# A change to a kernel

A Trainium2 kernel in raw Bass. Each change is traced through the code before it is run; then its result is given, and at the end why.

## The inputs

From the reference program:

~~~python
kernel_name = 'mk_perceiver_d1_seqx_r2_f1a7f1'
~~~

The reference program's inputs, by name, type and shape:

~~~text
x: float32 [2, 512, 512]
ctx_1024: float32 [2, 8192, 512]
_lenS2: int32 [2]
L0_xattn_W: float32 [512, 512]
L0_xattn_b: float32 [512]
L0_attn_W_attn: float32 [512, 1536]
L0_attn_W_proj: float32 [512, 512]
L0_ffn_norm_gamma: float32 [512]
L0_ffn_slot_norm_gamma: float32 [512]
L0_ffn_slot_embeds: float32 [8, 256, 512]
L0_ffn_w1: float32 [8, 512, 2048]
L0_ffn_b1: float32 [8, 2048]
L0_ffn_w2: float32 [8, 2048, 512]
L0_ffn_b2: float32 [8, 512]
~~~

## The kernel

This version passes the check below. Parts that the changes do not touch are left out, as marked.

~~~python
from contextlib import ExitStack
import concourse.bass as bass
from concourse import mybir
ALU = mybir.AluOpType
ACT = mybir.ActivationFunctionType
AX = mybir.AxisListType
F32 = mybir.dt.float32
F16 = mybir.dt.float16
BF16 = mybir.dt.bfloat16
I32 = mybir.dt.int32
P = 128
D = 512
DC = D // P
B = 2
NQ = 512
QT = NQ // P
T = B * QT
NK = 8192
KT = NK // P
CT = 4
KC = KT // CT
H = 16
HD = D // H
E = 8
ES = 256
M = E * ES
# ... lines 27 to 29 left out
UP = 32.0
DOWN = 1.0 / (UP * UP)
EXP_UP = 7.0
NEG = -1e13
EPS = 1e-5
MASKED = -1e30
C_ID = 0
C_ONE = C_ID + P
C_SET = C_ONE + P
# ... lines 39 to 41 left out
C_CAUSAL = C_DECAY + QT * P
C_END = C_CAUSAL + P
N_CTX = B * 2 * KC
N_WO, N_WQ, N_WK, N_WV, N_WP = range(N_CTX, N_CTX + 5)
# ... lines 46 to 49 left out
def products_after(n):
    if isinstance(n, int) and n >= N_CTX:
        if n < N_EXP:
            return 4 * N_CTX + SMALL * (n + 1 - N_CTX)
        return 4 * N_CTX + SMALL * 5 + 4 * (n + 1 - N_EXP)
    return 4 * n + 4
def program(nc, x, ctx_stream, square_stream, expert_stream, lens, xattn_b, gamma, slot_gamma,
            slot_embeds, b1, b2, consts, out):
    with ExitStack() as ctx:
        def sb(name, shape, dt):
            return ctx.enter_context(nc.sbuf_tensor(name, shape, dt))
        def sem(name):
            return ctx.enter_context(nc.semaphore(name))
        def dram(name, shape, dt):
            return nc.dram_tensor(name, shape, dt, kind="Internal").ap()
        psum = ctx.enter_context(nc.psum_tensor("psum", [P, 8, 512], F32))
        S = sb("S", [P, KT, 512], F32)
        A = sb("A", [P, 16, 512], F32)
        raw = sb("raw", [P, 2, CT * 512], F32)
        whi = sb("whi", [P, 2, CT, 512], F16)
        wlo = sb("wlo", [P, 2, CT, 512], F16)
        cst = sb("cst", [P, C_END], F32)
        run_max = sb("run_max", [P, 512], F32)
        run_sum = sb("run_sum", [P, 512], F32)
        bcast = sb("bcast", [P, 512], F32)
        diag = sb("diag", [P, 4, P], F32)
        qneg = sb("qneg", [P, 512], F32)
# ... lines 77 to 82 left out
        causal16 = sb("causal16", [P, P], BF16)
        one16 = sb("one16", [P, 2], F16)
        bn6 = sb("bn6", [P, T, 6], F32)
        mean_var = sb("mean_var", [P, T, 2], F32)
# ... lines 87 to 92 stand in the diff
        head_sum = sb("head_sum", [P, 2, QT], F32)
        head_rec = sb("head_rec", [P, 2, QT], F32)
        row_max = sb("row_max", [P, QT], F32)
        row_part = sb("row_part", [P, MC, QT], F32)
# ... lines 97 to 105 left out
        def view(buf, at, n, dt, *dims):
            v = buf[:, at:at + n, :].rearrange("p a b -> p (a b)")
            if dt != F32:
                v = v.bitcast(dt)
            names = "abc"[:len(dims)]
            if len(dims) > 1:
                v = v.rearrange(f"p ({' '.join(names)}) -> p {' '.join(names)}", **dict(zip(names, dims)))
            return v
        def flat(v):
            return v.rearrange("p a n -> p (a n)")
        NH = B * H
        qT = [view(A, 4 * i, 4, F16, DC, T * P) for i in range(2)]
        pp = [[view(A, 8 + 4 * u + 2 * i, 2, F16, CT, 512) for i in range(2)] for u in range(2)]
        resid = view(S, 0, 8, F32, T, 512)
        tT = [view(S, 8 + 4 * i, 4, F16, DC, T * P) for i in range(2)]
        nat = view(S, 16, 8, F32, T, 512)
        q_stack = view(S, 24, 16, F16, B, H, NQ)
        k_stack = view(S, 40, 16, F16, B, H, NQ)
        o_nat = view(S, 56, 8, F32, T, 512)
        v_nat = [view(S, 56 + 4 * i, 4, F16, NH, QT, HD) for i in range(2)]
        y_nat = view(S, 16, 8, F32, QT, NH, HD)
# ... lines 127 to 134 left out
        snT = [view(S, 32 + 8 * i, 8, F16, DC, M) for i in range(2)]
        L = view(S, 48, 16, F32, QT, M)
        se_nat = view(S, 48, 16, F32, M // P, 512)
# ... lines 138 to 151 left out
        o_scratch = dram("o_scratch", [P, QT * 512], F32)
        slots_dram = dram("slots_dram", [E, P, 2, DC, B, ES], F16)
        comb_dram = dram("comb_dram", [E, P, 2, B, 2, NQ], F16)
        raw_loaded = [sem(f"raw_loaded{u}") for u in range(2)]
        split_hi = sem("split_hi")
# ... lines 157 to 163 stand in the diff
        std_ready = sem("std_ready")
        squares_ready = sem("squares_ready")
        z_ready = sem("z_ready")
        rows_ready = sem("rows_ready")
        turned = sem("turned")
        turned_hi = sem("turned_hi")
        turned_lo = sem("turned_lo")
        scores_kept = sem("scores_kept")
        max_kept = sem("max_kept")
        sum_kept = sem("sum_kept")
# ... lines 174 to 185 stand in the diff
        q_stacked = sem("q_stacked")
        k_stacked = sem("k_stacked")
        head_scores = sem("head_scores")
        head_maxed = sem("head_maxed")
# ... lines 190 to 237 left out
        TURN_X, TURN_O, TURN_HN, TURN_Y, TURN_XN, TURN_SN = (T * i for i in range(6))
        ROWS_X, ROWS_HN, ROWS_XN, ROWS_SN = 0, T, 2 * T, 3 * T
        SCORE_BANKS = [(0, [(0, 0), (2, P)]), (1, [(1, 0)]), (2, [(3, 0)])]
        SCORE_COL = {q: n for n, q in enumerate([0, 2, 1, 3])}
        TURN_BANKS = [(3, [(0, 0)]), (4, [(1, 0), (3, 3 * P)]), (5, [(2, 0)])]
        BLOCK_AT = {0: 0, 1: 512, 3: 512 + 3 * P, 2: 1024}
        PROB_AT = {q: q * (q + 1) // 2 * P for q in range(QT)}
        STACKED = 16 * B * (P // HD) ** 2
# ... lines 246 to 274 stand in the diff
            for w, (stack, done, parts) in enumerate(((q_stack, q_stacked, (0, 0, 1, 1)),
                                                      (k_stack, k_stacked, (0, 1, 0, 1)))):
                sp.wait_ge(qkv_lo, T * (w + 1))
                if w:
                    sp.wait_ge(split_lo, N_EXP - 1)
                    load(N_EXP % 2, expert_stream[0])
                for j in range(P // HD):
                    for g, part in enumerate(parts):
                        for b in range(B):
                            sp.dma_start(stack[HD * g:HD * (g + 1), b, j::P // HD, :],
                                         qk[w][part][HD * j:HD * (j + 1), :, b * NQ:(b + 1) * NQ]
                                         ).then_inc(done, 16)
            sp.wait_ge(head_y, NH)
            sp.dma_start(se_nat, slot_embeds.rearrange("(t p) d -> p t d", p=P)).then_inc(se_loaded, 16)
            sp.wait_ge(split_lo, N_EXP)
# ... lines 290 to 299 left out
            def store_combine(g):
                b, mc = divmod(g, MC)
                sp.wait_ge(comb_lo, 4 * (g + 1))
# ... lines 303 to 305 left out
            def store_slots(g):
                b, mc = divmod(g, MC)
                sp.wait_ge(slot_lo, g + 1)
# ... lines 309 to 328 left out
            def expert_loads(e, u, first=False, last=False):
                for s in range(3 if first else 2, 8 if last else 10):
# ... lines 331 to 339 left out
                    if s == 8:
                        if not first:
                            sp.wait_ge(comb_mm, T * e)
# ... lines 343 to 349 left out
            for t in range(T):
                sp.wait_ge(comb_kept, T * (E - 1) + t + 1)
                sp.dma_start(out_rows[:, t, :], resid[:, t, :]).then_inc(stored, 16)
            sp.wait_ge(stored, 16 * T)
        @block.gpsimd
        def _(pool):
            for b in range(B):
                if b:
                    pool.wait_ge(stat_mm, 3 * b)
                nc.gpsimd.memset(run_sum[:, :], 0.0).then_inc(sum_kept, 1)
                with pool.Fori(0, KC) as j:
                    pool.wait_ge(exp_done, KC * b + j + 1)
                    for k in range(CT):
                        tile = 4 * j + k
                        pool.wait_ge(sum_kept, (KT + 1) * b + 1 + tile)
                        nc.gpsimd.tensor_tensor(
                            run_sum[:, :], run_sum[:, :], flat(S[:, bass.ds(tile, 1), :]),
                            ALU.add).then_inc(sum_kept, 1)
                if b == 0:
                    pool.wait_ge(o_ready, QT)
                    pool.dma_start(o_scratch, flat(S[:, KT - QT:KT, :])).then_inc(o_moved, 16)
            with pool.Fori(0, NH // 2) as i:
                for u in range(2):
                    pool.wait_ge(head_hi, 2 * i + u + 1)
                    nc.gpsimd.tensor_tensor(prob_16[u][1], prob_t[u], prob_16[u][0],
                                            ALU.subtract).then_inc(head_lo, 1)
            for g in range(GROUPS):
                pool.wait_ge(slot_hi, g + 1)
                nc.gpsimd.tensor_tensor(slots_16[:, 1, :, :], slots, slots_16[:, 0, :, :],
                                        ALU.subtract).then_inc(slot_lo, 1)
        @block.scalar
        def _(act):
            def hi_part(pair, u):
                n = 2 * pair + u
                act.wait_ge(raw_loaded[u], 16 * pair + 16)
                if not (isinstance(n, int) and n < 2):
# ... lines 386 to 404 stand in the diff
                if b == 0:
                    hi_part(0, 1)
                    hi_part(1, 0)
                with act.Fori(start + (b == 0), start + KC // 2) as i:
                    hi_part(i, 1)
                    hi_part(i + 1, 0)
                def probabilities(i, u):
                    j = 2 * i + u - KC * (2 * b + 1)
                    act.wait_ge(shifted, KC * b + j + 1)
                    act.nop(nofuse=True)
                    s = S[:, bass.ds(CT * j, CT), :]
                    nc.scalar.activation(s, s, ACT.Exp, bias=exp_up[:, 0:1],
                                         scale=DOWN / D ** 0.5).then_inc(exp_done, 1)
                    act.wait_ge(exp_done, KC * b + j + 1)
                    act.wait_ge(products, products_after(2 * i + u - 2))
# ... lines 420 to 434 stand in the diff
                if len(dst.shape) == 3:
                    src = src.rearrange("p (h d) -> p h d", h=H)
# ... lines 437 to 443 stand in the diff
            for t in range(T):
                b, k = divmod(t, QT)
                qkv_high(N_WV, t, v_nat[0][:, b * H:(b + 1) * H, k, :])
                if t == 0:
                    hi_part(N_WP // 2, N_WP % 2)
            def head_exponentials(g, u):
                for n, (bank, tiles) in enumerate(SCORE_BANKS):
# ... lines 451 to 453 left out
                    for q, at in tiles:
                        c, width = SCORE_COL[q], (q + 1) * P
                        last = nc.scalar.activation(
                            prob[u][:, PROB_AT[q]:PROB_AT[q] + width], psum[:, bank, at:at + width], ACT.Exp,
                            bias=head_bias[:, u, c:c + 1], scale=DOWN / HD ** 0.5,
                            accum_out=head_sum[:, u, q:q + 1])
                    last.then_inc(head_exp, 1)
            def head_high(g, u):
# ... lines 462 to 464 left out
                nc.scalar.activation(prob_16[u][0], prob_t[u], ACT.Copy).then_inc(head_hi, 1)
# ... lines 466 to 471 left out
            with act.Fori(2, NH // 2 - 1) as i:
                for u in range(2):
                    head_exponentials(2 * i + u + 1, 1 - u)
                    head_high(2 * i + u, u)
# ... lines 476 to 484 stand in the diff
            for t in range(T):
                act.wait_ge(z_ready, t + 1)
                squares(nat[:, t, :], t)
            nc.scalar.activation(sq_root[:, 0:T], sq_sum[:, 0:T], ACT.Sqrt).then_inc(std_ready, 1)
            act.wait_ge(se_loaded, 16)
            for t in range(M // P):
                squares(se_nat[:, t, :], T + t)
            nc.scalar.activation(sq_root[:, T:], sq_sum[:, T:], ACT.Sqrt).then_inc(std_ready, 1)
# ... lines 493 to 500 stand in the diff
                act.wait_ge(disp_exp, g + 1)
                if g >= 2:
                    act.wait_ge(slot_mm, 4 * (g - 1))
                nc.scalar.activation(disp_16[g % 2][0], disp, ACT.Copy).then_inc(disp_hi, 1)
            def combine_exp(g):
# ... lines 506 to 509 left out
                for q in range(QT):
                    last = nc.scalar.activation(comb[:, q, :], L[:, q, mc * 512:(mc + 1) * 512], ACT.Exp,
                                                bias=row_bias[:, b, q:q + 1],
                                                accum_out=row_sum[:, b, q, mc:mc + 1])
                last.then_inc(comb_exp, 1)
            def combine_high(g):
                if g:
                    act.wait_ge(comb_moved, 32 * g)
                for m in range(4):
                    act.wait_ge(comb_turned, 4 * g + m + 1)
                    nc.scalar.activation(comb_16[0][:, m, :], psum[:, 2 + m % 2, :], ACT.Copy).then_inc(comb_hi, 1)
            def slots_high(g):
# ... lines 522 to 525 left out
                nc.scalar.activation(slots_16[:, 0, :, :], slots, ACT.Copy).then_inc(slot_hi, 1)
            def keep_logits(g, rows):
# ... lines 528 to 531 left out
                for q in rows:
                    act.wait_ge(logit_mm, QT * g + q + 1)
                    nc.scalar.activation(L[:, q, mc * 512:(mc + 1) * 512], psum[:, q % 2, :], ACT.Copy,
                                         scale=DOWN).then_inc(logit_kept, 1)
# ... lines 536 to 558 left out
            def hidden(e, hc, s):
# ... lines 560 to 563 left out
                for k in range(CT):
                    act.wait_ge(products, products_after(N_EXP - 1) + 4 * (8 * e + s) + k + 1)
                    act.nop(nofuse=True)
                    nc.scalar.activation(hid[:, k, :], psum[:, k, :], ACT.Gelu,
                                         bias=b1_cols[:, bass.ds(CT * q + k, 1)], scale=DOWN).then_inc(hid_done, 1)
                act.wait_ge(hid_done, CT * q + CT)
                nc.scalar.activation(hid_16[hc % 2][0], hid, ACT.Copy, scale=UP).then_inc(hid_hi, 1)
            def out_high(e):
# ... lines 572 to 574 left out
                nc.scalar.activation(eo_16[0], eo, ACT.Copy).then_inc(eo_hi, 1)
# ... lines 576 to 601 left out
        def _(dve):
            steps = [0]
            def link(ins):
                steps[0] += 1
                ins.then_inc(dve_step, 1)
                dve.wait_ge(dve_step, steps[0])
            def lo_part(pair, u):
                dve.wait_ge(split_hi, 2 * pair + u + 1)
# ... lines 610 to 631 stand in the diff
                        psum[:, (first + t) % 4, :].rearrange("p (c n) -> p c n", c=DC), scale,
                        hi[:, :, t * P:(t + 1) * P], ALU.mult, ALU.subtract).then_inc(turned_lo, 1)
# ... lines 634 to 648 stand in the diff
                link(nc.vector.tensor_scalar(kmask[:, :], cst[:, C_KPOS:C_KPOS + KT], lens_f[:, b:b + 1],
                                             None, ALU.is_ge))
                if b:
                    dve.wait_ge(o_moved, 16)
                def keep_scores(i, u, k):
                    tile = CT * (2 * i + u - 2 * KC * b) + k
                    dve.wait_ge(products, 4 * (2 * i + u) + k + 1)
                    nc.vector.scalar_tensor_tensor(
                        flat(S[:, bass.ds(tile, 1), :]), qneg[:, :],
                        kmask[:, bass.ds(tile, 1)], psum[:, k, :], ALU.mult, ALU.add).then_inc(scores_kept, 1)
                def keep_maximum(i, u, k):
                    tile = CT * (2 * i + u - 2 * KC * b) + k
                    dve.wait_ge(scores_kept, KT * b + tile + 1)
                    dve.wait_ge(max_kept, (KT + 1) * b + tile + 1)
                    nc.vector.tensor_tensor(run_max[:, :], run_max[:, :], flat(S[:, bass.ds(tile, 1), :]),
                                            ALU.max).then_inc(max_kept, 1)
                nc.vector.memset(run_max[:, :], -3.0e38).then_inc(max_kept, 1)
                start = b * N_CTX // 4
                with dve.Fori(start, start + KC // 2) as i:
                    for u in range(2):
# ... lines 669 to 673 left out
                        keep_maximum(i, u, CT - 1)
                dve.wait_ge(stat_mm, 3 * b + 1)
                link(nc.vector.tensor_reduce(col[:, :], psum[:, 0, :].rearrange("p (a n) -> p a n", a=QT),
                                             AX.X, ALU.max))
# ... lines 678 to 683 stand in the diff
                                            ALU.subtract).then_inc(shifted, 1)
                def p_low(i, u):
                    j = 2 * i + u - KC * (2 * b + 1)
                    dve.wait_ge(p_hi, KC * b + j + 1)
                    nc.vector.tensor_tensor(pp[u][1], S[:, bass.ds(CT * j, CT), :], pp[u][0],
# ... lines 689 to 696 stand in the diff
                    shift(i + 1, 0)
                    p_low(i, 1)
                    lo_part(i + 1, 0)
# ... lines 700 to 703 left out
                lo_part(last, 0)
                dve.wait_ge(stat_mm, 3 * b + 3)
                link(nc.vector.reciprocal(rcol[:, :], psum[:, CT - 1, 0:2 * QT].rearrange("p (a n) -> p a n", n=2)[:, :, 0]))
# ... lines 707 to 727 stand in the diff
                if len(dst.shape) == 3:
                    src = src.rearrange("p (h d) -> p h d", h=H)
# ... lines 730 to 736 stand in the diff
            for t in range(T):
                b, k = divmod(t, QT)
                qkv_low(2, t, *(v_nat[i][:, b * H:(b + 1) * H, k, :] for i in (1, 0)))
                if t == 0:
                    lo_part(N_WP // 2, N_WP % 2)
            def head_maxima(g, u):
                for n, (bank, tiles) in enumerate(SCORE_BANKS):
# ... lines 744 to 751 left out
                    cols = slice(c0, c0 + len(tiles))
                    nc.vector.tensor_scalar(head_bias[:, u, cols], head_max[:, u, cols], -DOWN / HD ** 0.5, EXP_UP,
                                            ALU.mult, ALU.add).then_inc(head_maxed, 1)
# ... lines 755 to 764 left out
            def head_reciprocal(g, u):
                if not isinstance(g, int) or g >= 2:
                    dve.wait_ge(head_kept, g - 1)
                nc.vector.reciprocal(head_rec[:, u, :], head_sum[:, u, :]).then_inc(head_rec_ready, 1)
            def head_keep(g, u):
                dve.wait_ge(head_rec_ready, g + 1)
                dve.wait_ge(head_y, g + 1)
                nc.vector.scalar_tensor_tensor(
                    y_nat[:, :, bass.ds(g, 1), :].rearrange("p q a d -> p (q a) d"),
                    psum[:, 6 + u, 0:QT * HD].rearrange("p (q d) -> p q d", q=QT), 1.0 / UP,
                    head_rec[:, u, :].unsqueeze(2).broadcast_to([P, QT, HD]), ALU.mult, ALU.mult).then_inc(head_kept, 1)
# ... lines 776 to 789 left out
            for g in range(NH - 2, NH):
                head_decay(g, g % 2)
                head_keep(g - 2, g % 2)
# ... lines 793 to 803 stand in the diff
                cols = slice(first, first + n)
                link(nc.vector.tensor_scalar(sq_root[:, cols], sq_root[:, cols], 1e-12, None, ALU.max))
                link(nc.vector.reciprocal(sq_rec[:, cols], sq_root[:, cols]))
                link(nc.vector.tensor_scalar(sq_rec[:, cols], sq_rec[:, cols], D ** 0.5, None, ALU.mult))
                for t in range(n):
# ... lines 809 to 821 stand in the diff
            def disp_maxima(g):
                mc = g % MC
                nc.vector.tensor_reduce(bcast[:, :], L[:, :, mc * 512:(mc + 1) * 512].rearrange("p q n -> p n q"),
# ... lines 825 to 829 left out
            def row_maxima(g):
# ... lines 831 to 833 left out
                if mc == MC - 1:
                    link(nc.vector.tensor_reduce(row_max[:, :], row_part[:, :, :].rearrange("p m q -> p q m"),
                                                 AX.X, ALU.max))
                    nc.vector.tensor_scalar(row_bias[:, b, :], row_max[:, :], -1.0, EXP_UP, ALU.mult,
                                            ALU.add).then_inc(row_biased, 1)
            def disp_subtract(g):
# ... lines 840 to 843 left out
                nc.vector.tensor_tensor(disp, L[:, :, mc * 512:(mc + 1) * 512],
                                        psum[:, 5, :].unsqueeze(1).broadcast_to([P, QT, 512]),
                                        ALU.subtract).then_inc(disp_shift, 1)
# ... lines 847 to 854 left out
            def keep_slots(g, c):
                dve.wait_ge(slot_mm, 4 * g + c + 1)
                nc.vector.tensor_tensor(slots[:, c, :], psum[:, 6 + c % 2, :], qneg[:, :],
                                        ALU.mult).then_inc(slot_kept, 1)
            def combine_low(g):
                for m in range(4):
                    dve.wait_ge(comb_hi, 4 * g + m + 1)
                    nc.vector.tensor_tensor(comb_16[1][:, m, :], psum[:, 2 + m % 2, :], comb_16[0][:, m, :],
                                            ALU.subtract).then_inc(comb_lo, 1)
# ... lines 864 to 905 left out
            def out_low(e):
                dve.wait_ge(eo_hi, e + 1)
                nc.vector.tensor_tensor(eo_16[1], eo, eo_16[0], ALU.subtract).then_inc(eo_lo, 1)
            def keep_combined(e):
                for t in range(T):
                    dve.wait_ge(comb_mm, T * e + t + 1)
                    nc.vector.scalar_tensor_tensor(resid[:, t, :], psum[:, t % 4, :], row_rec[:, t:t + 1],
                                                   resid[:, t, :], ALU.mult, ALU.add).then_inc(comb_kept, 1)
# ... lines 914 to 945 left out
        def _(pe):
            def product(out_, lhs, rhs, start, stop):
                nc.tensor.matmul(out_, lhs[0], rhs[0], start=start, stop=False)
# ... lines 949 to 955 stand in the diff
                    for c in range(DC):
                        last = nc.tensor.transpose(psum[:, (first + t) % 4, c * P:(c + 1) * P], src(t, c), ident)
                    last.then_inc(turned, 1)
            def src_ready(first, t):
                rows = {TURN_X: ROWS_X, TURN_HN: ROWS_HN, TURN_XN: ROWS_XN, TURN_SN: ROWS_SN}
                if first in rows:
                    pe.wait_ge(rows_ready, rows[first] + t + 1)
            def rows_of(buf):
# ... lines 964 to 971 stand in the diff
                    pe.wait_ge(split_lo, 2 * i + u + 1)
                    for k in range(CT):
                        if not (isinstance(j, int) and j == 0):
                            pe.wait_ge(scores_kept, KT * b + CT * (j - 1) + k + 1)
# ... lines 976 to 980 left out
                        last.then_inc(products, 1)
# ... lines 982 to 987 left out
                pe.wait_ge(max_kept, (KT + 1) * (b + 1))
                for q in range(QT):
                    last = nc.tensor.transpose(psum[:, 0, q * P:(q + 1) * P], run_max[:, q * P:(q + 1) * P], ident)
                last.then_inc(stat_mm, 1)
# ... lines 992 to 1011 stand in the diff
                    values(i, 1)
                values(last_pair, 0)
                values(last_pair, 1, last=True)
                pe.wait_ge(sum_kept, (KT + 1) * (b + 1))
                for q in range(QT):
                    done = nc.tensor.matmul(psum[:, CT - 1, 2 * q:2 * q + 2], run_sum[:, q * P:(q + 1) * P], ones[:, 0:2],
                                            start=True, stop=True)
                done.then_inc(stat_mm, 1)
            def project(n, first):
                pe.wait_ge(split_lo, n + 1)
                for t in range(T):
                    pe.wait_ge(turned_lo, first + t + 1)
                    if t >= 4:
                        pe.wait_ge(proj_kept, (T if n == N_WP else 0) + t - 3)
                    for c in range(DC):
# ... lines 1027 to 1045 stand in the diff
                            rhs = [x_[:, c, :] for x_ in w[n % 2]]
                        else:
                            lhs = [x_[:, c, f * P:(f + 1) * P] for x_ in w[n % 2]]
                            rhs = [x_[:, c, b * NQ:(b + 1) * NQ] for x_ in tT]
                        last = product(psum[:, 4 + t % 4, :], lhs, rhs, c == 0, c == DC - 1)
                    last.then_inc(products, 1)
# ... lines 1052 to 1063 left out
            def turn_head(g, u):
# ... lines 1065 to 1067 left out
                for bank, tiles in TURN_BANKS:
                    for k, at in tiles:
                        for q in range(k, QT):
                            a_ = at + (q - k) * P
                            src = PROB_AT[q] + k * P
# ... lines 1073 to 1089 left out
            pe.wait_ge(setup_done, 4)
# ... lines 1091 to 1101 left out
            score_head(NH - 1, 1)
            for g in range(NH - 2, NH):
                turn_head(g, g % 2)
                head_out(g - 2, g % 2)
# ... lines 1106 to 1116 stand in the diff
                    last = nc.tensor.transpose(psum[:, 4, m * P:(m + 1) * P], bcast[:, m * P:(m + 1) * P], ident)
                last.then_inc(max_mm, 1)
            def spread_maxima(g):
                pe.wait_ge(max_diag, g + 1)
# ... lines 1121 to 1252 left out
def kernel(**inputs):
# ... lines 1254 to 1260 left out
    ctx_stream = np.empty((N_CTX, P, CT * 512), ctx.dtype)
# ... lines 1262 to 1268 left out
    square_stream = np.stack([cut(a["L0_xattn_W"].T, 512)]
# ... lines 1270 to 1284 left out
    consts = np.zeros((2, P, C_END), np.float32)
    rows = np.arange(P)
# ... lines 1287 to 1292 left out
    values = np.concatenate([np.ones(echoic - 1), fall])
# ... lines 1294 to 1311 left out
~~~

## The check

Each version is built for the chip and then run in the instruction-level simulator with its race detector on. The run must end, and the outputs must be finite and agree with the reference within bounds. A version can fail by a data race, a semaphore race, a deadlock, NaN or inf, wrong values, a read of memory that it has not written, or a refusal by the build. The simulator fills memory that was never written with NaN and refuses most reads of bytes that still belong to an earlier tile.

## Change 1, to the kernel above

~~~diff
--- before.py
+++ after.py
@@ -87,6 +87,7 @@
         var_eps = sb("var_eps", [P, 2 * T], F32)
         std = sb("std", [P, 2 * T], F32)
         rstd = sb("rstd", [P, 2 * T], F32)
+        table = sb("table", [P, B], F32)
         exp_up = sb("exp_up", [P, 1], F32)
         head_max = sb("head_max", [P, 2, QT], F32)
         head_bias = sb("head_bias", [P, 2, QT], F32)
@@ -157,7 +158,7 @@
         split_lo = sem("split_lo")
         products = sem("products")
         const_loaded = sem("const_loaded")
-        x_loaded = sem("x_loaded")
+        x_loaded = [sem(f"x_loaded{b}") for b in range(B)]
         dve_step = sem("dve_step")
         setup_done = sem("setup_done")
         var_ready = sem("var_ready")
@@ -174,12 +175,18 @@
         stat_mm = sem("stat_mm")
         stat_dve = sem("stat_dve")
         shifted = sem("shifted")
+        tile_shifted = sem("tile_shifted")
+        tile_exp = sem("tile_exp")
+        tile_hi = sem("tile_hi")
+        tile_lo = sem("tile_lo")
         exp_done = sem("exp_done")
         p_hi = sem("p_hi")
         p_lo = sem("p_lo")
         o_ready = sem("o_ready")
         o_moved = sem("o_moved")
         phase2_loaded = sem("phase2_loaded")
+        o_loaded = sem("o_loaded")
+        slot_gamma_loaded = sem("slot_gamma_loaded")
         proj_kept = sem("proj_kept")
         qkv_hi = sem("qkv_hi")
         qkv_lo = sem("qkv_lo")
@@ -246,29 +253,35 @@
         N_CHUNKS = N_EXP + 2 * E * HC
         @block.sync
         def _(sp):
+            x_rows = x.rearrange("b (t p) d -> p (b t) d", p=P)
+            def load(u, src):
+                sp.dma_start(raw[:, u, :], src).then_inc(raw_loaded[u], 16)
+            sp.dma_start(nat[:, 0:QT, :], x_rows[:, 0:QT, :]).then_inc(x_loaded[0], 16)
+            load(0, ctx_stream[0])
             sp.dma_start(cst[:, :], consts[0]).then_inc(const_loaded, 16)
             sp.dma_start(lens_i[:, :], lens.partition_broadcast(P)).then_inc(const_loaded, 16)
-            x_rows = x.rearrange("b (t p) d -> p (b t) d", p=P)
-            sp.dma_start(nat, x_rows).then_inc(x_loaded, 16)
-            def load(u, src):
-                sp.dma_start(raw[:, u, :], src).then_inc(raw_loaded[u], 16)
-            for u in range(2):
-                load(u, ctx_stream[u])
+            sp.dma_start(nat[:, QT:T, :], x_rows[:, QT:T, :]).then_inc(x_loaded[1], 16)
+            load(1, ctx_stream[1])
             with sp.Fori(1, N_CTX // 2) as i:
                 for u in range(2):
                     sp.wait_ge(split_lo, 2 * i + u - 1)
                     load(u, ctx_stream[bass.ds(2 * i + u, 1)].rearrange("a p n -> p (a n)"))
-            for n in (N_WO, N_WQ):
-                sp.wait_ge(split_lo, n - 1)
-                load(n % 2, square_stream[n - N_WO])
+            sp.wait_ge(split_lo, N_WO - 1)
+            load(N_WO % 2, square_stream[0])
+            sp.wait_ge(p_lo, KC * (B - 1) + 2)
+            sp.wait_ge(sum_kept, (KT + 1) * (B - 1) + 1 + 2 * CT)
+            for dst, src in ((resid, x_rows), (cst[:, C_SET:C_END], consts[1][:, C_SET:C_END]),
+                             (qneg[:, :], xattn_b.partition_broadcast(P)),
+                             (run_max[:, :], gamma.partition_broadcast(P))):
+                sp.dma_start(dst, src).then_inc(phase2_loaded, 16)
+            sp.wait_ge(p_lo, KC * B - 1)
+            sp.wait_ge(sum_kept, (KT + 1) * B - CT)
+            sp.wait_ge(o_moved, 16)
+            sp.dma_start(flat(o_nat[:, 0:QT, :]), o_scratch).then_inc(o_loaded, 16)
+            sp.wait_ge(split_lo, N_WQ - 1)
+            load(N_WQ % 2, square_stream[N_WQ - N_WO])
             sp.wait_ge(o_ready, T)
-            sp.wait_ge(o_moved, 16)
-            for dst, src in ((resid, x_rows), (flat(o_nat[:, 0:QT, :]), o_scratch),
-                             (cst[:, C_SET:C_END], consts[1][:, C_SET:C_END]),
-                             (qneg[:, :], xattn_b.partition_broadcast(P)),
-                             (run_max[:, :], gamma.partition_broadcast(P)),
-                             (run_sum[:, :], slot_gamma.partition_broadcast(P))):
-                sp.dma_start(dst, src).then_inc(phase2_loaded, 16)
+            sp.dma_start(run_sum[:, :], slot_gamma.partition_broadcast(P)).then_inc(slot_gamma_loaded, 16)
             for n in (N_WK, N_WV, N_WP):
                 sp.wait_ge(split_lo, n - 1)
                 load(n % 2, square_stream[n - N_WO])
@@ -386,19 +399,21 @@
                     act.wait_ge(products, products_after(n - 2))
                 nc.scalar.activation(flat(whi[:, u, :, :]), raw[:, u, :], ACT.Copy, scale=UP).then_inc(split_hi, 1)
             roots = [0]
-            def square_root(n):
+            def square_root(b):
+                cols = slice(QT * b, QT * (b + 1))
                 roots[0] += 1
                 act.wait_ge(var_ready, roots[0])
-                nc.scalar.activation(std[:, 0:n], var_eps[:, 0:n], ACT.Sqrt).then_inc(std_ready, 1)
+                nc.scalar.activation(std[:, cols], var_eps[:, cols], ACT.Sqrt).then_inc(std_ready, 1)
             def turn_hi(first, tiles, dst, scale):
-                for t in range(tiles):
+                for t in tiles:
                     act.wait_ge(turned, first + t + 1)
                     nc.scalar.activation(dst[:, :, t * P:(t + 1) * P],
                                          psum[:, (first + t) % 4, :].rearrange("p (c n) -> p c n", c=DC),
                                          ACT.Copy, scale=scale).then_inc(turned_hi, 1)
-            square_root(T)
+            square_root(0)
             hi_part(0, 0)
-            turn_hi(TURN_X, T, qT[0], UP)
+            turn_hi(TURN_X, range(0, QT), qT[0], UP)
+            square_root(1)
             act.wait_ge(setup_done, 3)
             for b in range(B):
                 start = b * N_CTX // 4
@@ -420,15 +435,37 @@
                     act.nop(nofuse=True)
                     nc.scalar.activation(pp[u][0], s, ACT.Copy).then_inc(p_hi, 1)
                 start += KC // 2
-                with act.Fori(start, start + KC // 2) as i:
+                nc.scalar.activation(table[:, b:b + 1], exp_up[:, 0:1], ACT.Exp)
+                if b:
+                    act.wait_ge(products, products_after(N_CTX // B - 1))
+                for k in range(CT):
+                    head_of = tile_shifted if k < CT - 1 else shifted
+                    act.wait_ge(head_of, (CT - 1) * b + k + 1 if k < CT - 1 else KC * b + 1)
+                    last = nc.scalar.activation(S[:, k, :], S[:, k, :], ACT.Exp, bias=exp_up[:, 0:1],
+                                                scale=DOWN / D ** 0.5)
+                    if k < CT - 1:
+                        last.then_inc(tile_exp, 1)
+                        act.wait_ge(tile_exp, (CT - 1) * b + k + 1)
+                    else:
+                        last.then_inc(exp_done, 1)
+                        act.wait_ge(exp_done, KC * b + 1)
+                    nc.scalar.activation(pp[0][0][:, k, :], S[:, k, :], ACT.Copy).then_inc(
+                        tile_hi if k < CT - 1 else p_hi, 1)
+                hi_part(start, 1)
+                if b == 0:
+                    turn_hi(TURN_X, range(QT, T), qT[0], UP)
+                probabilities(start, 1)
+                hi_part(start + 1, 0)
+                with act.Fori(start + 1, start + KC // 2) as i:
                     probabilities(i, 0)
                     hi_part(i, 1)
                     probabilities(i, 1)
                     hi_part(i + 1, 0)
-            turn_hi(TURN_O, T, tT[0], UP)
+            turn_hi(TURN_O, range(T), tT[0], UP)
             hi_part(N_WQ // 2, N_WQ % 2)
-            square_root(T)
-            turn_hi(TURN_HN, T, tT[0], UP)
+            square_root(0)
+            square_root(1)
+            turn_hi(TURN_HN, range(0, QT), tT[0], UP)
             def qkv_high(n, t, dst):
                 act.wait_ge(products, products_after(n - 1) + t + 1)
                 src = psum[:, 4 + t % 4, :]
@@ -437,7 +474,9 @@
                 nc.scalar.activation(dst, src, ACT.Copy, scale=1.0 / UP).then_inc(qkv_hi, 1)
             for w, n in enumerate((N_WQ, N_WK)):
                 for t in range(T):
-                    f, b = divmod(t, B)
+                    b, f = divmod(t, DC)
+                    if n == N_WQ and t == QT:
+                        turn_hi(TURN_HN, range(QT, T), tT[0], UP)
                     qkv_high(n, t, qk[w][0][:, f, b * NQ:(b + 1) * NQ])
                     if t == 0:
                         hi_part((n + 1) // 2, (n + 1) % 2)
@@ -476,9 +515,10 @@
             head_exponentials(NH - 1, 1)
             head_high(NH - 2, 0)
             head_high(NH - 1, 1)
-            turn_hi(TURN_Y, T, tT[0], UP)
+            turn_hi(TURN_Y, range(T), tT[0], UP)
             hi_part(N_EXP // 2, N_EXP % 2)
-            square_root(T)
+            square_root(0)
+            square_root(1)
             def squares(src, n):
                 nc.scalar.activation(bcast[:, :], src, ACT.Square, accum_out=sq_sum[:, n:n + 1]).then_inc(squares_ready, 1)
                 act.wait_ge(squares_ready, n + 1)
@@ -493,8 +533,8 @@
             for t in range(T):
                 act.wait_ge(rows_ready, ROWS_XN + t + 1)
                 nc.scalar.activation(xn_nat[0][:, t, :], nat[:, t, :], ACT.Copy, scale=UP).then_inc(xn_hi, 1)
-            turn_hi(TURN_XN, T, tT[0], UP)
-            turn_hi(TURN_SN, M // P, snT[0], UP)
+            turn_hi(TURN_XN, range(T), tT[0], UP)
+            turn_hi(TURN_SN, range(M // P), snT[0], UP)
             def disp_high(g):
                 act.wait_ge(disp_shift, g + 1)
                 nc.scalar.activation(disp, disp, ACT.Exp, bias=exp_up[:, 0:1]).then_inc(disp_exp, 1)
@@ -610,22 +650,24 @@
                 nc.vector.scalar_tensor_tensor(flat(wlo[:, u, :, :]), raw[:, u, :], UP, flat(whi[:, u, :, :]),
                                                ALU.mult, ALU.subtract).then_inc(split_lo, 1)
             roots = [0]
-            def layernorm(dst, src, done):
-                for t in range(T):
-                    last = nc.vector.bn_stats(bn6[:, t, :], src[:, t, :])
+            def statistics(src, t):
+                return nc.vector.bn_stats(bn6[:, t, :], src[:, t, :])
+            def layernorm(dst, src, b, last, done):
                 link(last)
-                for t in range(T):
+                tiles = range(QT * b, QT * (b + 1))
+                cols = slice(QT * b, QT * (b + 1))
+                for t in tiles:
                     last = nc.vector.bn_aggr(mean_var[:, t, :], bn6[:, t, :])
                 link(last)
-                nc.vector.tensor_scalar(var_eps[:, 0:T], mean_var[:, :, 1], EPS, None, ALU.add).then_inc(var_ready, 1)
+                nc.vector.tensor_scalar(var_eps[:, cols], mean_var[:, cols, 1], EPS, None, ALU.add).then_inc(var_ready, 1)
                 roots[0] += 1
                 dve.wait_ge(std_ready, roots[0])
-                link(nc.vector.reciprocal(rstd[:, 0:T], std[:, 0:T]))
-                for t in range(T):
+                link(nc.vector.reciprocal(rstd[:, cols], std[:, cols]))
+                for t in tiles:
                     nc.vector.tensor_scalar(dst[:, t, :], src[:, t, :], mean_var[:, t, 0:1], rstd[:, t:t + 1],
                                             ALU.subtract, ALU.mult).then_inc(done, 1)
             def turn_lo(first, tiles, dst, hi, scale):
-                for t in range(tiles):
+                for t in tiles:
                     dve.wait_ge(turned_hi, first + t + 1)
                     nc.vector.scalar_tensor_tensor(
                         dst[:, :, t * P:(t + 1) * P],
@@ -634,15 +676,20 @@
             def diagonals():
                 return nc.vector.tensor_tensor(diag[:, :, :], ident.unsqueeze(1).broadcast_to([P, 4, P]),
                                                col[:, :].unsqueeze(2).broadcast_to([P, 4, P]), ALU.mult)
+            def layernorm_x(b):
+                dve.wait_ge(x_loaded[b], 16)
+                for t in range(QT * b, QT * (b + 1)):
+                    last = statistics(nat, t)
+                layernorm(nat, nat, b, last, rows_ready)
+            nc.vector.memset(exp_up[:, :], EXP_UP).then_inc(setup_done, 1)
+            layernorm_x(0)
+            lo_part(0, 0)
+            turn_lo(TURN_X, range(0, QT), qT[1], qT[0], UP)
             dve.wait_ge(const_loaded, 32)
             nc.vector.tensor_copy(ident16[:, :], ident).then_inc(setup_done, 1)
             nc.vector.memset(one16[:, :], 1.0).then_inc(setup_done, 1)
-            nc.vector.memset(exp_up[:, :], EXP_UP).then_inc(setup_done, 1)
             link(nc.vector.tensor_copy(lens_f[:, :], lens_i[:, :]))
-            dve.wait_ge(x_loaded, 16)
-            layernorm(nat, nat, rows_ready)
-            lo_part(0, 0)
-            turn_lo(TURN_X, T, qT[1], qT[0], UP)
+            layernorm_x(1)
             for b in range(B):
                 link(nc.vector.tensor_scalar(qneg[:, :], cst[:, C_QPOS:C_QPOS + NQ], lens_f[:, b:b + 1],
                                              NEG * D ** 0.5 / DOWN, ALU.is_ge, ALU.mult))
@@ -678,6 +725,16 @@
                 diagonals().then_inc(stat_dve, 1)
                 dve.wait_ge(stat_mm, 3 * b + 2)
                 link(nc.vector.tensor_copy(bcast[:, :], psum[:, 1, :]))
+                for k in range(CT):
+                    nc.vector.tensor_tensor(S[:, k, :], S[:, k, :], bcast[:, :], ALU.subtract).then_inc(
+                        tile_shifted if k < CT - 1 else shifted, 1)
+                for k in range(CT):
+                    if k < CT - 1:
+                        dve.wait_ge(tile_hi, (CT - 1) * b + k + 1)
+                    else:
+                        dve.wait_ge(p_hi, KC * b + 1)
+                    nc.vector.tensor_tensor(pp[0][1][:, k, :], S[:, k, :], pp[0][0][:, k, :],
+                                            ALU.subtract).then_inc(tile_lo if k < CT - 1 else p_lo, 1)
                 def shift(i, u):
                     s = S[:, bass.ds(CT * (2 * i + u - KC * (2 * b + 1)), CT), :]
                     nc.vector.tensor_tensor(s, s, bcast[:, :].unsqueeze(1).broadcast_to([P, CT, 512]),
@@ -689,8 +746,14 @@
                                             ALU.subtract).then_inc(p_lo, 1)
                 last = (b + 1) * N_CTX // 4
                 start = last - KC // 2
-                shift(start, 0)
-                with dve.Fori(start, last - 1) as i:
+                shift(start, 1)
+                lo_part(start, 1)
+                if b == 0:
+                    turn_lo(TURN_X, range(QT, T), qT[1], qT[0], UP)
+                shift(start + 1, 0)
+                p_low(start, 1)
+                lo_part(start + 1, 0)
+                with dve.Fori(start + 1, last - 1) as i:
                     shift(i, 1)
                     p_low(i, 0)
                     lo_part(i, 1)
@@ -707,21 +770,22 @@
                 for q in range(QT):
                     nc.vector.tensor_scalar(S[:, KT - QT + q, :], psum[:, 4 + q, :], rcol[:, q:q + 1], 1.0 / UP,
                                             ALU.mult, ALU.mult).then_inc(o_ready, 1)
-            turn_lo(TURN_O, T, tT[1], tT[0], UP)
-            dve.wait_ge(phase2_loaded, 16 * 6)
+            turn_lo(TURN_O, range(T), tT[1], tT[0], UP)
+            dve.wait_ge(phase2_loaded, 16 * 4)
             nc.vector.tensor_copy(causal16[:, :], cst[:, C_CAUSAL:C_CAUSAL + P]).then_inc(setup_done, 1)
             link(nc.vector.tensor_tensor(resid, resid, qneg[:, :].unsqueeze(1).broadcast_to([P, T, 512]), ALU.add))
             lo_part(N_WQ // 2, N_WQ % 2)
-            def keep_projection(n):
-                for t in range(T):
-                    dve.wait_ge(products, products_after(n - 1) + t + 1)
-                    last = nc.vector.scalar_tensor_tensor(resid[:, t, :], psum[:, 4 + t % 4, :], DOWN, resid[:, t, :],
-                                                          ALU.mult, ALU.add)
-                    last.then_inc(proj_kept, 1)
-            keep_projection(N_WO)
-            dve.wait_ge(proj_kept, T)
-            layernorm(nat, resid, rows_ready)
-            turn_lo(TURN_HN, T, tT[1], tT[0], UP)
+            def keep_projection(n, dst, done):
+                for b in range(B):
+                    for t in range(QT * b, QT * (b + 1)):
+                        dve.wait_ge(products, products_after(n - 1) + t + 1)
+                        nc.vector.scalar_tensor_tensor(resid[:, t, :], psum[:, 4 + t % 4, :], DOWN, resid[:, t, :],
+                                                       ALU.mult, ALU.add).then_inc(proj_kept, 1)
+                        dve.wait_ge(proj_kept, (T if n == N_WP else 0) + t + 1)
+                        last = statistics(resid, t)
+                    layernorm(dst, resid, b, last, done)
+            keep_projection(N_WO, nat, rows_ready)
+            turn_lo(TURN_HN, range(0, QT), tT[1], tT[0], UP)
             def qkv_low(w, t, dst, hi):
                 dve.wait_ge(qkv_hi, T * w + t + 1)
                 src = psum[:, 4 + t % 4, :]
@@ -730,7 +794,9 @@
                 nc.vector.scalar_tensor_tensor(dst, src, 1.0 / UP, hi, ALU.mult, ALU.subtract).then_inc(qkv_lo, 1)
             for w, n in enumerate((N_WQ, N_WK)):
                 for t in range(T):
-                    f, b = divmod(t, B)
+                    b, f = divmod(t, DC)
+                    if n == N_WQ and t == QT:
+                        turn_lo(TURN_HN, range(QT, T), tT[1], tT[0], UP)
                     qkv_low(w, t, *(qk[w][i][:, f, b * NQ:(b + 1) * NQ] for i in (1, 0)))
                     if t == 0:
                         lo_part((n + 1) // 2, (n + 1) % 2)
@@ -793,11 +859,9 @@
                 head_reciprocal(g, g % 2)
             head_keep(NH - 2, 0)
             head_keep(NH - 1, 1)
-            turn_lo(TURN_Y, T, tT[1], tT[0], UP)
+            turn_lo(TURN_Y, range(T), tT[1], tT[0], UP)
             lo_part(N_EXP // 2, N_EXP % 2)
-            keep_projection(N_WP)
-            dve.wait_ge(proj_kept, 2 * T)
-            layernorm(nat, resid, z_ready)
+            keep_projection(N_WP, nat, z_ready)
             def rms_rows(first, n, buf, weight):
                 roots[0] += 1
                 dve.wait_ge(std_ready, roots[0])
@@ -809,13 +873,14 @@
                     nc.vector.scalar_tensor_tensor(buf[:, t, :], buf[:, t, :], sq_rec[:, first + t:first + t + 1],
                                                    weight, ALU.mult, ALU.mult).then_inc(rows_ready, 1)
             rms_rows(0, T, nat, run_max[:, :])
+            dve.wait_ge(slot_gamma_loaded, 16)
             rms_rows(T, M // P, se_nat, run_sum[:, :])
             for t in range(T):
                 dve.wait_ge(xn_hi, t + 1)
                 nc.vector.scalar_tensor_tensor(xn_nat[1][:, t, :], nat[:, t, :], UP, xn_nat[0][:, t, :],
                                                ALU.mult, ALU.subtract).then_inc(xn_lo, 1)
-            turn_lo(TURN_XN, T, tT[1], tT[0], UP)
-            turn_lo(TURN_SN, M // P, snT[1], snT[0], UP)
+            turn_lo(TURN_XN, range(T), tT[1], tT[0], UP)
+            turn_lo(TURN_SN, range(M // P), snT[1], snT[0], UP)
             def disp_low(g):
                 dve.wait_ge(disp_hi, g + 1)
                 nc.vector.tensor_tensor(disp_16[g % 2][1], disp, disp_16[g % 2][0], ALU.subtract).then_inc(disp_lo, 1)
@@ -949,7 +1014,7 @@
                 nc.tensor.matmul(out_, lhs[0], rhs[1], start=False, stop=False)
                 return nc.tensor.matmul(out_, lhs[1], rhs[0], start=False, stop=stop)
             def turn(first, tiles, src):
-                for t in range(tiles):
+                for t in tiles:
                     src_ready(first, t)
                     if first + t >= 4:
                         pe.wait_ge(turned_lo, first + t - 3)
@@ -964,8 +1029,8 @@
                 return lambda t, c: buf[:, t, c * P:(c + 1) * P]
             w = [[x_[:, u, :, :] for x_ in (whi, wlo)] for u in range(2)]
             pe.wait_ge(const_loaded, 32)
-            turn(TURN_X, T, rows_of(nat))
-            pe.wait_ge(turned_lo, T)
+            turn(TURN_X, range(0, QT), rows_of(nat))
+            pe.wait_ge(turned_lo, QT)
             for b in range(B):
                 def scores(i, u):
                     j = 2 * i + u - 2 * KC * b
@@ -992,20 +1057,34 @@
                 pe.wait_ge(stat_dve, b + 1)
                 nc.tensor.matmul(psum[:, 1, :], ones, diag[:, :, :].rearrange("p a n -> p (a n)"),
                                  start=True, stop=True).then_inc(stat_mm, 1)
-                def values(i, u, first=False, last=False):
+                if b == 0:
+                    pe.wait_ge(tile_shifted, 1)
+                    turn(TURN_X, range(QT, T), rows_of(nat))
+                def values(i, u, last=False):
                     j = 2 * i + u - KC * (2 * b + 1)
                     pe.wait_ge(split_lo, 2 * i + u + 1)
                     pe.wait_ge(p_lo, KC * b + j + 1)
                     for q in range(QT):
                         for k in range(CT):
                             done = product(psum[:, 4 + q, :], [x_[:, k, q * P:(q + 1) * P] for x_ in pp[u]],
-                                           [x_[:, k, :] for x_ in w[u]], first and k == 0, last and k == CT - 1)
+                                           [x_[:, k, :] for x_ in w[u]], False, last and k == CT - 1)
+                        done.then_inc(products, 1)
+                def first_values(i):
+                    pe.wait_ge(split_lo, 2 * i + 1)
+                    for k in range(CT):
+                        if k < CT - 1:
+                            pe.wait_ge(tile_lo, (CT - 1) * b + k + 1)
+                        else:
+                            pe.wait_ge(p_lo, KC * b + 1)
+                        for q in range(QT):
+                            done = product(psum[:, 4 + q, :], [x_[:, k, q * P:(q + 1) * P] for x_ in pp[0]],
+                                           [x_[:, k, :] for x_ in w[0]], k == 0, False)
                         done.then_inc(products, 1)
                 if b:
                     pe.wait_ge(o_ready, QT * b)
                 last_pair = (b + 1) * N_CTX // 4 - 1
                 start = last_pair + 1 - KC // 2
-                values(start, 0, first=True)
+                first_values(start)
                 values(start, 1)
                 with pe.Fori(start + 1, last_pair) as i:
                     values(i, 0)
@@ -1027,19 +1106,23 @@
                         last = product(psum[:, 4 + t % 4, :], [x_[:, c, t * P:(t + 1) * P] for x_ in tT],
                                        [x_[:, c, :] for x_ in w[n % 2]], c == 0, c == DC - 1)
                     last.then_inc(products, 1)
+            pe.wait_ge(o_loaded, 16)
+            turn(TURN_O, range(0, CT - 1), rows_of(o_nat))
             pe.wait_ge(o_ready, T)
-            pe.wait_ge(phase2_loaded, 16 * 6)
-            turn(TURN_O, T, rows_of(o_nat))
+            turn(TURN_O, range(CT - 1, T), rows_of(o_nat))
             project(N_WO, TURN_O)
-            turn(TURN_HN, T, rows_of(nat))
-            pe.wait_ge(turned_lo, TURN_HN + T)
+            turn(TURN_HN, range(0, QT), rows_of(nat))
+            pe.wait_ge(turned_lo, TURN_HN + QT)
             pe.wait_ge(proj_kept, T)
             for k, n in enumerate((N_WQ, N_WK, N_WV)):
                 pe.wait_ge(split_lo, n + 1)
                 for t in range(T):
                     if T * k + t >= 4:
                         pe.wait_ge(qkv_lo, T * k + t - 3)
-                    f, b = divmod(t, B)
+                    b, f = divmod(t, DC)
+                    if n == N_WQ and t == QT:
+                        turn(TURN_HN, range(QT, T), rows_of(nat))
+                        pe.wait_ge(turned_lo, TURN_HN + T)
                     for c in range(DC):
                         if n == N_WV:
                             lhs = [x_[:, c, t * P:(t + 1) * P] for x_ in tT]
@@ -1106,11 +1189,11 @@
             head_out(NH - 2, 0)
             head_out(NH - 1, 1)
             pe.wait_ge(head_kept, NH)
-            turn(TURN_Y, T, lambda t, c: y_nat[:, t % QT, H * (t // QT) + 4 * c:H * (t // QT) + 4 * c + 4, :].rearrange(
+            turn(TURN_Y, range(T), lambda t, c: y_nat[:, t % QT, H * (t // QT) + 4 * c:H * (t // QT) + 4 * c + 4, :].rearrange(
                 "p h d -> p (h d)"))
             project(N_WP, TURN_Y)
-            turn(TURN_XN, T, rows_of(nat))
-            turn(TURN_SN, M // P, rows_of(se_nat))
+            turn(TURN_XN, range(T), rows_of(nat))
+            turn(TURN_SN, range(M // P), rows_of(se_nat))
             def turn_maxima(g):
                 pe.wait_ge(cmax_ready, g + 1)
                 for m in range(4):
~~~

### Trace

1. The hunks, in order.
 - New SBUF `table` [P,2]. `x_loaded` becomes two semaphores. New semaphores are `tile_shifted/exp/hi/lo`, `o_loaded` and `slot_gamma_loaded`.
 - sync: x arrives in two halves into `nat[:,0:4]` and `nat[:,4:8]`. The phase-2 loads move earlier behind `p_lo` and `sum_kept`. `o_scratch` gets `o_loaded`, and slot_gamma gets its own semaphore.
 - scalar: `square_root(b)` works on halves. `turn_hi` takes a range. The first value chunk is done tile by tile. `turn_hi(TURN_X, range(QT, T))` moves into batch 0's value pass. HN is turned in halves and the q/k order becomes `b, f`.
 - vector: halved layernorm, tile-by-tile shift and low part, the late `turn_lo` for x tiles 4..7, statistics inside `keep_projection`.
 - tensor: x tiles 4..7 are turned after batch 0's statistics. `first_values` loops k outside q. `TURN_O` is split 0..2 and 3..7. HN is turned in halves.

2. Start-up semaphores. DVE runs `layernorm_x(0)`, `lo_part(0,0)`, `turn_lo` 0..3, the setup copies and `layernorm_x(1)`. ACT runs root 1, `hi_part(0,0)`, `turn_hi` 0..3, root 2, then `setup_done` 3. PE waits `const_loaded` 32 and `rows_ready` 1..4. The two roots pair with `var_ready` 1 and 2. There are six half layernorms in all, so `rms_rows` waits for `std_ready` 7 and 8, which match the two later Sqrt activations. No cycle appears.

3. `exp_up` is now set before the constants arrive; ACT still waits `setup_done` 3, after all three increments. `table` is written from `exp_up` only, and no printed line reads it.

4. Where do x tiles 4..7 live until PE turns them? `nat = view(S, 16, 8, F32, T, 512)`: each tile is 512 fp32, so `nat[:,t]` is S tile 16+t. Rows 4..7 are S tiles 20..23. `layernorm_x(1)` writes the normalised rows there before the `for b in range(B)` loop on DVE.

5. What writes S before the late turn? `keep_scores` writes `S[:, bass.ds(tile, 1), :]` with `tile = CT * (2 * i + u - 2 * KC * b) + k`. KT is 64, CT 4, KC 16. For b=0, i runs 0..7.
 - First trip: i=0,u=0 gives tiles 0..3.
 - Middle trip: i=2,u=1 gives 4*5+k = tiles 20..23.
 - Last trip: i=7,u=1 gives tiles 60..63.
 So chunk 5 replaces all of `nat[:,4:8]` with batch 0's scores.

6. Is the turn possibly ahead of chunk 5? PE does `turn(TURN_X, range(0, QT), ...)`, waits `turned_lo` QT, runs all the scores of b=0, waits `max_kept` 65, does the statistics, waits `tile_shifted` 1, and only then runs `turn(TURN_X, range(QT, T), rows_of(nat))`. `src_ready` asks for `rows_ready` 5..8, long since met by the lost rows. The removed full turn with `pe.wait_ge(turned_lo, T)` had emptied `nat` before any score was kept. The late transposes therefore take scores as x.

7. Could this be a race rather than wrong data? DVE's keeps of chunk 5 precede `max_kept` 65, on which PE waited, so the read is ordered after the writes. The next writer of tiles 20..23 is `shift` of chunk 5. DVE first runs `shift(start, 1)`, `lo_part(start, 1)` and `turn_lo(TURN_X, range(QT, T), ...)`, which needs the transposes complete through `turned_hi`. Everything is ordered, and all the bytes are written.

8. What numbers result? The scores in S are raw PSUM products, x times 32 against ctx times 32, so 1024 times a 512-term dot product; masked entries, whose query and key positions are both at or past the length, add `NEG * D ** 0.5 / DOWN`, about -2.3e17. `turn_hi` multiplies by UP = 32 again and stores into `qT[0]`, F16, whose largest finite value is 65504. Normalised x against context of order one gives about 1024*22*32, roughly 7e5, and a masked entry is far beyond. The F16 value becomes inf, and `turn_lo` forms `psum*32 - inf`, also infinite. Batch 1's products then mix infinities of both signs: NaN. Were the conversion to clip, or the context tiny, the result would be finite but wrong. The Trainium skill does not say which the fp16 conversion does on overflow.

9. Banks of the late turn: t=4..7 use banks 0..3. `tile_shifted` 1 follows the linked copy of bank 1, and bank 0's reduce precedes `stat_dve`. Banks 2 and 3 were drained before `max_kept` 65. No conflict is found.

10. First value chunk. `first_values` raises `products` four times, once per k, the same count as `values`. Each q has its own bank 4+q with start at k=0. The PSUM page of the Trainium skill has a first-matmul flag clear bits over the bank holding its output, so interleaving four banks keeps the groups apart. For b=1 ACT waits `products_after(31)` = 128 before overwriting `pp[0]`.

11. Early phase-2 loads. `p_lo` 18 and `sum_kept` 65+1+8 = 74 cover chunks 0 and 1 of b=1, which are S tiles 0..7 = `resid`. For `o_nat[:,0:4]`, S 56..59 is chunk 14: `p_lo` 31 and `sum_kept` 126 cover tile 59. `run_sum` is replaced after `o_ready` T, behind `stat_mm` 6. The sync order holds up no producer of those counts: only chunk 64's split and earlier streams are needed, and those are already loaded.

12. HN halves. PE turns tiles 0..3, projects q at t=0..3 with b=0, then turns 4..7 and waits `TURN_HN + T`. ACT and DVE insert their half at the same t == QT. The counts agree, and columns 512 onward of `tT` are filled before the b=1 products.

13. Weighing. The one fault is certain on every schedule: `nat[:,4:8]` is overwritten by batch 0's scores before its transpose. It is ordered, so it should raise no race, and no wait hangs. Its first visible effect should be fp16 overflow in batch 1's `qT`, then inf and NaN. Finite wrong values are the lesser alternative.

Verdict before the run: it produces NaN or inf (chance of passing: 4 in 100).

### Result

The version produced NaN or inf.

~~~text
NonfiniteError: A has 60609 nonfinite elements, 92.48199462890625%
~~~

## Trying a fix

Step 8 predicts this. The message's 65536-element extent (60609 is 92.48 percent) fits one `turn_hi` block of `qT[0]`, a view of `A`: 128 by 4 by 128. Batch 1's rows need storage outside `S`; `pp`'s space in `A` stays unwritten until the late turn.

~~~diff
--- before.py
+++ after.py
@@ -121,4 +121,5 @@
         tT = [view(S, 8 + 4 * i, 4, F16, DC, T * P) for i in range(2)]
         nat = view(S, 16, 8, F32, T, 512)
+        x_nat = view(A, 8, 8, F32, T, 512)
         q_stack = view(S, 24, 16, F16, B, H, NQ)
         k_stack = view(S, 40, 16, F16, B, H, NQ)
@@ -257,9 +258,9 @@
             def load(u, src):
                 sp.dma_start(raw[:, u, :], src).then_inc(raw_loaded[u], 16)
-            sp.dma_start(nat[:, 0:QT, :], x_rows[:, 0:QT, :]).then_inc(x_loaded[0], 16)
+            sp.dma_start(x_nat[:, 0:QT, :], x_rows[:, 0:QT, :]).then_inc(x_loaded[0], 16)
             load(0, ctx_stream[0])
             sp.dma_start(cst[:, :], consts[0]).then_inc(const_loaded, 16)
             sp.dma_start(lens_i[:, :], lens.partition_broadcast(P)).then_inc(const_loaded, 16)
-            sp.dma_start(nat[:, QT:T, :], x_rows[:, QT:T, :]).then_inc(x_loaded[1], 16)
+            sp.dma_start(x_nat[:, QT:T, :], x_rows[:, QT:T, :]).then_inc(x_loaded[1], 16)
             load(1, ctx_stream[1])
             with sp.Fori(1, N_CTX // 2) as i:
@@ -680,6 +681,6 @@
                 dve.wait_ge(x_loaded[b], 16)
                 for t in range(QT * b, QT * (b + 1)):
-                    last = statistics(nat, t)
-                layernorm(nat, nat, b, last, rows_ready)
+                    last = statistics(x_nat, t)
+                layernorm(x_nat, x_nat, b, last, rows_ready)
             nc.vector.memset(exp_up[:, :], EXP_UP).then_inc(setup_done, 1)
             layernorm_x(0)
@@ -1030,5 +1031,5 @@
             w = [[x_[:, u, :, :] for x_ in (whi, wlo)] for u in range(2)]
             pe.wait_ge(const_loaded, 32)
-            turn(TURN_X, range(0, QT), rows_of(nat))
+            turn(TURN_X, range(0, QT), rows_of(x_nat))
             pe.wait_ge(turned_lo, QT)
             for b in range(B):
@@ -1060,5 +1061,5 @@
                 if b == 0:
                     pe.wait_ge(tile_shifted, 1)
-                    turn(TURN_X, range(QT, T), rows_of(nat))
+                    turn(TURN_X, range(QT, T), rows_of(x_nat))
                 def values(i, u, last=False):
                     j = 2 * i + u - KC * (2 * b + 1)
~~~

`x_nat` rows 4 to 7 are exactly `pp[1]`, which ACT first writes in `probabilities(start, 1)`, after its late `turn_hi` has waited for those transposes. Rows 0 to 3 share `pp[0]` and are turned before any score. No count changes and no SBUF is added. What remains is a left-out early use of `A`, or a fault that the NaN hid, such as `qk` overlapping `nat` in the split HN turn; the layout makes both unlikely. Chance of passing: 85 in 100.

The patched version passed the check.

The pass bears out the cause: batch 1's rows now survive until the late turn; the patched version was not run on a chip. The patch cures the fault with no wait added and keeps the late turn. "`pp`'s space in `A` stays unwritten until the late turn" holds for `pp[1]`; ACT may write `pp[0]` earlier, after rows 0 to 3 are turned. Moving those rows was not needed. The lines that define `qk` are left out, so the pass, and not the printed layout, speaks against `qk` overlapping `nat`.

## Why change 1 failed

The deciding rule is that a live buffer may not be overwritten before its last read, and that waits which order the overwrite first do not save it. It comes from the code, which orders the accesses, so a chip would also use scores as x (not run). Before the change, all eight tiles were turned and `pe.wait_ge(turned_lo, T)` passed before any score was kept.

The trace in hindsight. The forecast before the run of change 1 was right. Steps 4 to 6 decided it, and step 8 supplied the overflow. Step 8's context of order one was a guess; the reported share fits it. Its doubt whether the F16 conversion clips is answered for the simulator by the nonfinite values. Step 7's view that the accesses are ordered agrees with the message, which reports no race. Steps 9 to 12 found no second fault, and the patched version passes with the banks, counts and waits they traced left as they were.

To carry over. When a change delays the last read of a buffer that is a view of a larger one, list every write to the larger buffer's tiles between the old and new place of the read, by tile number. Orderly waits do not help if the bytes have already been reused.
